# A change to a kernel

A Trainium2 kernel in raw Bass. Each change is traced through the code before it is run; then its result is given, and at the end why.

## The inputs

From the reference program:

~~~python
kernel_name = 'mk_macaron_d1_jaxref_r8_ea4a94'
~~~

The reference program's inputs, by name, type and shape:

~~~text
L0_attn_x: float32 [4, 1024, 128]
L0_attn_w_down_q: float32 [64, 128]
L0_attn_w_down_kv: float32 [64, 128]
L0_attn_w_up_q: float32 [1024, 64]
L0_attn_w_up_k: float32 [1024, 64]
L0_attn_w_up_v: float32 [1024, 64]
L0_attn_w_out: float32 [128, 1024]
L0_attn_ln_scale: float32 [128]
L0_attn_ln_bias: float32 [128]
L0_ffn_Wg: float32 [8, 128, 128]
L0_ffn_Wu: float32 [8, 128, 128]
L0_ffn_Wd: float32 [8, 128, 128]
L0_ffn_Wr: float32 [128, 8]
L0_ffn_temperature: float32 [1]
~~~

## The kernel

This version passes the check below. Parts that the changes do not touch are left out, as marked.

~~~python
from contextlib import ExitStack
import numpy as np
import concourse.bass as bass
from concourse import mybir
F32 = mybir.dt.float32
F16 = mybir.dt.float16
ALU = mybir.AluOpType
ACT = mybir.ActivationFunctionType
AX = mybir.AxisListType
B, S, D = 4, 1024, 128
H, DH = 16, 64
E, I = 8, 128
P = 128
# ... lines 14 to 16 left out
TB = S // P
PAIRS = H // 2
UNITS = B * PAIRS
EPS = 1e-5
ZONE_LOW = float(0.5 - np.log(4.0 / 3.0))
CENTER = float(1.0 / np.e)
Z_LOW = float(np.log(ZONE_LOW / (1.0 - ZONE_LOW)))
# ... lines 24 to 37 left out
def build(nc, x, wg, wu, wd, wr, temp, wdq, wdkv, wup_in, wuv, wo, lns, lnb, rope, out):
    with ExitStack() as ctx:
        def sb(name, shape, dt=F32):
            return ctx.enter_context(nc.sbuf_tensor(name, shape, dt))
        def sem(name):
            return ctx.enter_context(nc.semaphore(name))
        ps = ctx.enter_context(nc.psum_tensor("ps", [P, 8, 512], F32))
        xg = sb("xg", [P, B + 2, TB, D])
# ... lines 46 to 55 stand in the diff
        GT = (B + 2) * TB
        stat6 = sb("stat6", [P, 2, TB, 6])
        mean, var, m_sum, m_dif, v_sum = (sb(n, [P, 2, TB]) for n in ("mean", "var", "mean_sum", "mean_dif", "var_sum"))
        tanh_bias = sb("tanh_bias", [P, 2])
        rs0, rs1, root_tmp, rstd, nmr, rstd2, rr, nmrr, rstd_1 = (
            sb(n, [P, GT]) for n in ("var_eps", "minus_half_var", "root_tmp", "rstd", "minus_mean_rstd", "rstd2", "rstd_both",
# ... lines 62 to 68 left out
        wd2 = sb("wd2", [P, 2, 3, P], F16)
        lnsb = sb("lnsb", [P, 2])
        cs = sb("cs", [P, 2, S])
        big = 26 * 1024
        area = sb("area", [P, big])
        area_at = [0]
        def carve(n, dt=F32):
            words = n if dt is F32 else n // 2
            a = area[:, area_at[0]:area_at[0] + words]
# ... lines 78 to 86 stand in the diff
        st_dn = carve(2 * P)
        st_r = carve(E)
        staging_end = area_at[0]
        s_x = [sem(f"x_loaded_{n}") for n in range(B)]
        s_w = [sem(n + "_loaded") for n in ("wr", "wg", "wu", "wd")]
        s_up, s_small, s_rope = sem("up_w_loaded"), sem("small_loaded"), sem("rope_loaded")
        s_id, s_idz, s_c0 = sem("ident_ready"), sem("ident_zeroed"), sem("consts_ready")
        s_hi, s_lo, s_wc = sem("w_hi_done"), sem("w_lo_done"), sem("wc_product")
        s_wch, s_wcr = sem("wc_hi_done"), sem("wc_read")
        s_uph, s_upl, s_dnh, s_dnl = sem("up_hi_done"), sem("up_lo_done"), sem("down_hi_done"), sem("down_lo_done")
# ... lines 97 to 103 stand in the diff
            load_x(0)
            sp.dma_start(st_r, wr).then_inc(s_w[0], 16)
# ... lines 106 to 112 stand in the diff
            sp.dma_start(cs[:], rope).then_inc(s_rope, 16)
        def load_scalar(act):
            act.dma_start(st_v.rearrange("p (j r) -> p j r", j=PAIRS), wuv.rearrange("(j p) r -> p j r", p=P)).then_inc(s_small, 16)
            act.dma_start(st_o.rearrange("p (j d) -> p j d", j=PAIRS), wo.rearrange("(j p) d -> p j d", p=P)).then_inc(s_small, 16)
            act.dma_start(rtemp[:, 0:1], temp.rearrange("(p a) -> p a", a=1).broadcast_to([P, 1])).then_inc(s_small, 16)
# ... lines 118 to 121 left out
        def high_halves(act):
            for n, (src, hi, _) in enumerate(split):
                act.wait_ge(s_w[n], 16)
                nc.scalar.copy(hi, src).then_inc(s_hi, 1)
        def low_halves(pool):
            for n, (src, hi, lo) in enumerate(split):
                pool.wait_ge(s_w[n], 16)
                pool.wait_ge(s_hi, n + 1)
                nc.gpsimd.tensor_tensor(lo, src, hi, ALU.subtract).then_inc(s_lo, 1)
        def identities(pool):
            nc.gpsimd.memset(ident[:], 0.0).then_inc(s_idz, 1)
            nc.gpsimd.memset(ident16[:], 0.0).then_inc(s_idz, 1)
            pool.wait_ge(s_idz, 2)
            for m in (ident, ident16):
# ... lines 136 to 142 stand in the diff
            nc.vector.memset(tanh_bias[:, 1:2], (0.5 - CENTER) * 0.5 / 0.3).then_inc(s_c0, 1)
            for e in range(E):
                nc.vector.memset(rev[:, e:e + 1], float(E - e)).then_inc(s_c0, 1)
            nc.vector.memset(xg[:, 0], 0.0).then_inc(s_c0, 1)
            nc.vector.memset(xg[:, B + 1], 0.0).then_inc(s_c0, 1)
        def latent_out_product(pe):
            pe.wait_ge(s_small, 112)
            for hh in range(2):
                rows = slice(64 * hh, 64 * hh + 64)
# ... lines 152 to 157 left out
        def latent_out_high(act):
            act.wait_ge(s_wc, 1)
            for rows, js, bank in wc_parts:
                nc.scalar.copy(wc_hi[rows, js, :], ps[rows, bank, :].rearrange("p (j d) -> p j d", d=D)).then_inc(s_wch, 1)
        def latent_out_low(v):
            for n, (rows, js, bank) in enumerate(wc_parts):
                v.wait_ge(s_wch, n + 1)
                nc.vector.tensor_tensor(wc_lo[rows, js, :], ps[rows, bank, :].rearrange("p (j d) -> p j d", d=D),
                                        wc_hi[rows, js, :], ALU.subtract).then_inc(s_wcr, 1)
        def up_high(act, w):
            act.wait_ge(s_up, 16)
            nc.scalar.copy(wup[:, w, 0, :], st_up[:, w, :]).then_inc(s_uph, 1)
        def up_low(pool, n):
            w, cols = n // 2, slice(512 * (n % 2), 512 * (n % 2) + 512)
            pool.wait_ge(s_uph, w + 1)
            nc.gpsimd.tensor_tensor(wup[:, w, 1, cols], st_up[:, w, cols], wup[:, w, 0, cols], ALU.subtract).then_inc(s_upl, 1)
        def down_high(act, n):
            k, r = n // 2, n % 2
            nc.scalar.copy(wd2[:, k, 0, 64 * r:64 * r + 64], st_dn[:, 64 * k:64 * k + 64]).then_inc(s_dnh, 1)
        def down_low(v, n):
            k, r = n // 2, n % 2
            v.wait_ge(s_dnh, n + 1)
            nc.vector.tensor_tensor(wd2[:, k, 1, 64 * r:64 * r + 64], st_dn[:, 64 * k:64 * k + 64],
                                    wd2[:, k, 0, 64 * r:64 * r + 64], ALU.subtract).then_inc(s_dnl, 1)
# ... lines 182 to 190 left out
        def chain(v, s, p, count):
            at = [0]
            def link(make, back=1):
                done = p * count + (at[0] + 1 - back)
                if done > 0:
                    v.wait_ge(s, done)
# ... lines 197 to 199 left out
        def norm(v, g, s_chain, s_done, twice=False):
            count = NORM2_LINKS if twice else NORM_LINKS
            link, at = chain(v, s_chain, g, count)
            at_g = bass.ds(g * TB, TB)
            v_e, m_h, rt, tm, nm, rt2, both, nmb, plus1 = (
                t[:, at_g] for t in (rs0, rs1, rstd, root_tmp, nmr, rstd2, rr, nmrr, rstd_1))
            kind = 1 if twice else 0
            m_, var_, ms, md, vs = (t[:, kind, :] for t in (mean, var, m_sum, m_dif, v_sum))
            m_e, v_e_, m_o, v_o_ = (stat6[:, kind, :, c] for c in (1, 2, 4, 5))
            def stats(n):
                xj = xg[:, bass.ds(g, 1), n, :].rearrange("p b d -> p (b d)")
                at[0] += 1
                nc.vector.bn_stats(stat6[:, kind, n, :], xj).then_inc(s_chain, 1)
            made = [lambda: nc.vector.tensor_tensor(ms, m_e, m_o, ALU.add),
                    lambda: nc.vector.tensor_tensor(md, m_e, m_o, ALU.subtract),
                    lambda: nc.vector.tensor_tensor(vs, v_e_, v_o_, ALU.add),
                    lambda: nc.vector.scalar_tensor_tensor(md, md, 0.25, md, ALU.mult, ALU.mult),
                    lambda: nc.vector.tensor_scalar(m_, ms, 0.5, None, ALU.mult),
                    lambda: nc.vector.scalar_tensor_tensor(var_, vs, 1.0 / D, md, ALU.mult, ALU.add)]
            backs = [1, 2, 3, 2, 2, 2]
            made.append(lambda: nc.vector.tensor_scalar(v_e, var_, EPS, None, ALU.add))
            inverse_root(made.append, v_e, m_h, rt, tm)
            if twice:
                made += [lambda: nc.vector.tensor_tensor(v_e, var_, rt, ALU.mult),
                         lambda: nc.vector.tensor_tensor(v_e, v_e, rt, ALU.mult),
                         lambda: nc.vector.tensor_scalar(v_e, v_e, EPS, None, ALU.add)]
                inverse_root(made.append, v_e, m_h, rt2, tm)
                made += [lambda: nc.vector.tensor_tensor(both, rt, rt2, ALU.mult),
                         lambda: nc.vector.scalar_tensor_tensor(nmb, m_, -1.0, both, ALU.mult, ALU.mult)]
            def last():
                assert at[0] == count, at
                v.wait_ge(s_chain, g * count + count)
                if twice:
                    nc.vector.tensor_scalar(plus1, rt, 1.0, None, ALU.add)
                nc.vector.scalar_tensor_tensor(nm, m_, -1.0, rt, ALU.mult, ALU.mult).then_inc(s_done, 1)
            backs += [1] * (len(made) - len(backs))
            return ([lambda n=n: stats(n) for n in range(TB)]
                    + [lambda make=make, back=back: link(make, back) for make, back in zip(made, backs)] + [last])
# ... lines 238 to 243 left out
        s_qz = sem("qk_zeroed")
# ... lines 245 to 274 left out
        s_op = sem("latents_loaded")
        s_cv, s_wcc, s_wu = ([sem(f"{n}_loaded_{k}") for k in range(2)] for n in ("cv", "wc", "wu"))
        s_mf, s_mr = sem("misc_filled"), sem("misc_read")
        s_rc, s_rh, s_rl = sem("rotated_sum"), sem("rotated_hi"), sem("rotated_lo")
        s_sq, s_sk = sem("q_stacked"), sem("k_stacked")
        s_mch, s_m16, s_mrow = sem("max_chain"), sem("max_f16"), sem("max_row_stored")
        s_s, s_e32, s_e16 = sem("scores"), sem("exp_f32"), sem("exp_hi")
        s_pd, s_pp = sem("p_lo_dve"), sem("p_lo_pool")
        s_pv, s_rs, s_cx = sem("pv"), sem("row_sums_inverted"), sem("context")
        s_oh = sem("context_T_hi")
        def latents_of(sp, w):
            b_ = w // PAIRS
            sp.dma_start(lat[:, 0, :], cq_t[:, bass.ds(b_ * S, S)]).then_inc(s_op, 16)
            sp.dma_start(lat[:, 1, :], ckv_t[:, bass.ds(b_ * S, S)]).then_inc(s_op, 16)
# ... lines 289 to 292 left out
        def latent_rows(sp, w, slot):
            sp.dma_start(cv_cur[:, slot].rearrange("p t r -> p (t r)"),
                         cv_all[:].rearrange("p t r -> p (t r)")[:, bass.ds((w // PAIRS) * (TB * CV), TB * CV)]).then_inc(s_cv[slot], 16)
        def out_weights(sp, w, slot):
            j_ = w % PAIRS
            sp.dma_start(wc_cur[:, slot, 0, :], wc_hi[:].rearrange("p j d -> p (j d)")[:, bass.ds(j_ * D, D)]).then_inc(s_wcc[slot], 16)
            sp.dma_start(wc_cur[:, slot, 1, :], wc_lo[:].rearrange("p j d -> p (j d)")[:, bass.ds(j_ * D, D)]).then_inc(s_wcc[slot], 16)
        def ffn(name):
# ... lines 301 to 350 stand in the diff
                    def transpose(p, a):
                        pe.wait_ge(s_xn, 2 * p + (a + 1))
                        if a == 1:
                            pe.wait_ge(s_xlo, 2 * p + 1)
                        elif p > 0:
                            pe.wait_ge(s_y, 2 * p - 1)
                        for j in range(4):
                            last = nc.tensor.transpose(ps[:, 7, P * j:P * j + P], xn[:, a, j, :], ident[:])
                        last.then_inc(s_xT, 1)
                    def router(p):
                        pe.wait_ge(s_xlo, 2 * p + 2)
                        for j in range(TB):
                            cols = bass.ds(p * S + P * j, P)
                            for k, (a, b) in enumerate(((xt_hi, wr_hi), (xt_hi, wr_lo), (xt_lo, wr_hi))):
                                last = nc.tensor.matmul(ps[:, 7, E * j:E * j + E], a[:, cols], b[:],
                                                        start=(j == 0 and k == 0), stop=(k == 2), skip_group_check=True)
                        last.then_inc(s_z, 1)
                    def weight_rows(p, a):
                        if a == 0:
                            pe.wait_ge(s_routed, p + 1)
                            if p > 0:
                                pe.wait_ge(s_y, 2 * p)
# ... lines 373 to 399 stand in the diff
                            pe.wait_ge(s_wt, 2 * t + 2)
                        if k == E:
                            if last_turn:
# ... lines 403 to 418 stand in the diff
                            i = t * 16 + k
                            t2, k2 = (t, k + 2) if k < 14 else (t + 1, k - 14)
                            ahead = k < 14 or not last
                            if ahead:
                                gate_up(i + 2, t2, k2)
                            if not last and k == 5:
                                router(t + 1)
# ... lines 426 to 438 stand in the diff
                        pe.wait_ge(s_lo, 1)
# ... lines 440 to 454 stand in the diff
                    def normed(p, a):
                        act.wait_ge(s_rstd, p + 1)
                        if p > 0:
                            act.wait_ge(s_xT, 2 * p + (a - 1))
                        for j in range(4):
                            n = 4 * a + j
                            xj = xg[:, bass.ds(p + 1, 1), n, :].rearrange("p b d -> p (b d)")
                            at_n = bass.ds((p + 1) * TB + n, 1)
                            last = nc.scalar.activation(xn[:, a, j, :], xj, ACT.Identity, scale=rstd[:, at_n], bias=nmr[:, at_n])
                        last.then_inc(s_xn, 1)
                    def hi(p, a):
                        act.wait_ge(s_xT, 2 * p + (a + 1))
                        nc.scalar.copy(xt_hi[:, bass.ds(p * S + 512 * a, 512)], ps[:, 7, :]).then_inc(s_xhi, 1)
# ... lines 468 to 470 left out
                    def tanh_dist(p):
# ... lines 472 to 474 left out
                            nc.scalar.activation(t01[:, m], th_, ACT.Tanh, scale=0.5 * 0.5 / width,
                                                 bias=tanh_bias[:, m:m + 1]).then_inc(s_tt, 1)
                        act.wait_ge(s_tt, 2 * p + 2)
# ... lines 478 to 497 stand in the diff
                                if k in (2, 4):
                                    hi(t + 1, (k - 2) // 2)
# ... lines 500 to 512 stand in the diff
                    normed(0, 1)
                    hi(0, 0)
                    hi(0, 1)
                    if first:
                        high_halves(act)
                        act.wait_ge(s_c0, 2)
                    tanh_z(0)
# ... lines 520 to 526 stand in the diff
                    turns(turn)
                @block.gpsimd
                def _(pool):
# ... lines 530 to 547 stand in the diff
                    def lo(p, a):
                        v.wait_ge(s_xhi, 2 * p + (a + 1))
                        cols = bass.ds(p * S + 512 * a, 512)
                        nc.vector.tensor_tensor(xt_lo[:, cols], ps[:, 7, :], xt_hi[:, cols], ALU.subtract).then_inc(s_xlo, 1)
                    def logits(p):
                        v.wait_ge(s_z, p + 1)
                        nc.vector.tensor_scalar(z, ps[:, 7, 0:TB * E].rearrange("p (t e) -> p t e", e=E), rtemp[:, 0:1],
                                                None, ALU.mult).then_inc(s_zr, 1)
                    def wide(t):
                        return t.unsqueeze(2).broadcast_to([P, TB, E])
                    def flat(t):
                        return t.rearrange("p t e -> p (t e)")
                    def route(p):
# ... lines 561 to 567 stand in the diff
                            parts.append(lambda: link(make, back))
                        parts.append(lambda: v.wait_ge(s_ex, p + 1))
                        do(lambda: ts(abs01, abs01, 0.5, None, ALU.add))
                        do(lambda: nc.vector.reciprocal(ex, abs01))
# ... lines 572 to 578 stand in the diff
                        do(lambda: tr(r0, w, AX.X, ALU.add), 2)
                        do(lambda: tr(r3, t0, AX.X, ALU.max), 2)
                        do(lambda: ts(r1, r0, 1e-8, None, ALU.is_lt), 2)
                        do(lambda: tt(oh, t0, wide(r3), ALU.is_equal), 2)
                        do(lambda: stt(fbm, oh, -4.0, fb_all, ALU.mult, ALU.add))
                        do(lambda: tr(r4, fbm, AX.X, ALU.max))
                        do(lambda: tt(fb, fb_all, wide(r1), ALU.mult), 2)
                        do(lambda: tt(t1, fbm, wide(r4), ALU.is_equal), 2)
                        do(lambda: tt(t1, t1, idx, ALU.mult))
                        do(lambda: tr(r5, t1, AX.X, ALU.max))
                        do(lambda: tt(t1, t1, wide(r5), ALU.is_equal))
                        do(lambda: tt(oh, oh, t1, ALU.add))
                        do(lambda: tt(fb, fb, oh, ALU.mult))
                        do(lambda: tt(w, w, fb, ALU.add))
# ... lines 593 to 605 stand in the diff
                        y_ = ps[:, 6 + a, :].rearrange("p (t d) -> p t d", d=D)
                        nc.vector.scalar_tensor_tensor(xq, y_, 0.5, xq, ALU.mult, ALU.add).then_inc(s_y, 1)
                    def turn(t, last):
# ... lines 609 to 611 left out
                        after_[9].append(lambda: add_y(t, 0))
                        if not last:
                            between[3].append(lambda: lo(t + 1, 0))
# ... lines 615 to 622 stand in the diff
                                            if parts:
                                                part_list[k].append(parts.pop(0))
                                assert not parts, len(parts)
                        if first:
                            parts = norm(v, t + 0, s_an, s_ann, True)
                            for k in range(1, 16):
                                mine, others = [parts.pop(0) for _ in range(min(3, len(parts)))], after_[k]
                                after_[k] = []
                                if k == 1:
                                    after_[k].append(others.pop(0))
# ... lines 633 to 636 left out
                            assert not parts
                        if first and last:
                            for k in range(4):
                                after_[9 + k].append(lambda k=k: down_low(v, k))
                            for k in range(13):
# ... lines 642 to 659 stand in the diff
                    v.sem_inc(s_ch, NORM_LINKS)
                    for f in norm(v, 1, s_ch, s_rstd):
                        f()
                    if first:
# ... lines 664 to 670 left out
                    nc.vector.memset(ps[:, 7, :], 0.0).then_inc(s_y0, 1)
# ... lines 672 to 689 left out
        s_out = sem("out_written")
        s_an, s_ann = sem("attention_norm_chain"), sem("attention_norms")
# ... lines 692 to 698 left out
        s_yr, s_yn, s_yT = sem("y_residual"), sem("yn_done"), sem("yT_done")
        s_h32, s_hhi, s_hlo = sem("h32_done"), sem("hT_hi"), sem("hT_lo")
        s_lat, s_lhi, s_llo = sem("latents_product"), sem("latents_hi"), sem("latents_lo")
        with nc.Block() as block:
# ... lines 703 to 712 left out
            def _(v):
# ... lines 714 to 718 left out
                for q in range(NQ + 1):
                    some_norm(3)
                    if q < NQ:
# ... lines 722 to 724 left out
                        nc.vector.tensor_scalar(h32[:, q % 2, :], ps[:, q % 2, :], lnsb[:, 0:1], lnsb[:, 1:2],
                                                ALU.mult, ALU.add).then_inc(s_h32, 1)
                        some_norm(3)
                        v.wait_ge(s_yn, q + 1)
                        for n in range(4 * q, 4 * q + 4):
                            nc.vector.tensor_scalar(xs[:, n, :], xs[:, n, :], rstd_1[:, TB + n:TB + n + 1], nmr[:, TB + n:TB + n + 1],
                                                    ALU.mult, ALU.add).then_inc(s_yr, 1)
                            some_norm(1)
                    if q >= 1:
                        p, cols, bank = q - 1, slice(512 * q - 512, 512 * q), 2 + 3 * ((q - 1) % 2)
                        for k, dst in enumerate((cq_t, ckv_t)):
                            v.wait_ge(s_lhi, 3 * p + k + 1)
                            nc.vector.tensor_tensor(dst[64:128, cols], ps[64:128, bank + k, :], dst[64:128, cols],
                                                    ALU.subtract).then_inc(s_llo, 1)
                        v.wait_ge(s_lhi, 3 * p + 3)
                        cvt = cv_all[:, 4 * p:4 * p + 4, :]
                        nc.vector.tensor_tensor(cvt[:, :, DH + 1:CV], ps[:, bank + 2, 0:256].rearrange("p (t r) -> p t r", r=DH),
                                                cvt[:, :, 0:DH], ALU.subtract).then_inc(s_llo, 1)
            @block.gpsimd
            def _(pool):
                for q in range(NQ):
# ... lines 746 to 749 left out
                    nc.gpsimd.tensor_tensor(hh_lo[:, q % 2, :], h32[:, q % 2, :], hh_hi[:, q % 2, :],
                                            ALU.subtract).then_inc(s_hlo, 1)
            @block.scalar
            def _(act):
                def normed(q):
                    if q >= 2:
                        act.wait_ge(s_yT, q - 1)
                    if q == NQ - 2:
                        act.wait_ge(s_ann, B + 1)
# ... lines 759 to 763 left out
                def latents(q):
                    cols, bank = slice(512 * q, 512 * q + 512), 2 + 3 * (q % 2)
                    for k, dst in enumerate((cq_t, ckv_t)):
                        act.wait_ge(s_lat, 3 * q + k + 1)
                        nc.scalar.copy(dst[:, cols], ps[:, bank + k, :]).then_inc(s_lhi, 1)
                    act.wait_ge(s_lat, 3 * q + 3)
                    nc.scalar.copy(cv_all[:, 4 * q:4 * q + 4, 0:DH],
                                   ps[:, bank + 2, 0:256].rearrange("p (t r) -> p t r", r=DH)).then_inc(s_lhi, 1)
                normed(0)
                for q in range(NQ):
# ... lines 774 to 778 left out
                    nc.scalar.copy(hh_hi[:, q % 2, :], h32[:, q % 2, :]).then_inc(s_hhi, 1)
# ... lines 780 to 783 left out
            def _(pe):
# ... lines 785 to 792 left out
                for q in range(NQ):
                    if q + 1 < NQ:
                        transposes(q + 1)
                    bank = 2 + 3 * (q % 2)
# ... lines 797 to 804 left out
                    for j in range(4):
                        cols = slice(P * j, P * j + P)
# ... lines 807 to 822 left out
        before = [letters[c].pop(0) for c in "rrrrrrrrssssaaaaaassaaaaaassaaaambbbbbbbb"]
        assert not any(letters.values())
        read_before = {item: n + 1 for n, item in enumerate(before)}
        after = [("OT", -1, 0, 0), ("OT", -1, 0, 1), ("OP", -1, 0, 0), ("OP", -1, 0, 1)]
# ... lines 827 to 838 left out
        with nc.Block() as block:
            @block.tensor
            def _(pe):
                def misc(item, u, k, n, par, ot_read=None):
                    kind, off, hd, i = item
                    w, slot = u + off, (k + off) % 2
                    bank = ps[:, 6 + par, :]
# ... lines 846 to 889 left out
                def pv(u, k, s, kk):
# ... lines 891 to 899 left out
                    for j in range(4):
                        c = 512 * kk + P * j
                        o = ps[:, 4 + (s // 4) % 2, (DH + 1) * j:(DH + 1) * (j + 1)]
                        first = kt == 0 and j == 0
                        nc.tensor.matmul(o, p_hi[:, s % 4, c:c + P], cv_cur[:, k, kt, 0:DH + 1], start=first, stop=False,
                                         skip_group_check=True)
# ... lines 906 to 910 left out
                def prologue():
                    pe.sem_inc(s_pv, 3)
# ... lines 913 to 942 left out
            def _(v):
                def misc(item, u, k, n, par):
                    kind, off, hd, i = item
                    w = u + off
                    bank = ps[:, 6 + par, :]
                    v.wait_ge(s_mf, n + 1)
                    if kind == "R":
# ... lines 950 to 952 left out
                        nc.vector.tensor_tensor((ra, rb)[sw][:, c % 2, :], bank, cs[:, sw, 512 * half_:512 * half_ + 512],
                                                ALU.mult).then_inc(s_mr, 1)
                    elif kind == "A":
                        qt, kh = i // 2, i % 2
                        nc.vector.tensor_reduce(mx[:, hd, kh, qt:qt + 1], bank, AX.X, ALU.max).then_inc(s_mr, 1)
                        if i == 15:
# ... lines 959 to 961 left out
                            nc.vector.tensor_scalar(m16[:, hd, :], mm[:, hd, :], 1.0 / MAX_SCALE, None, ALU.mult).then_inc(s_m16, 1)
                    elif kind == "M":
                        if w > 0:
                            v.wait_ge(s_mrow, (w * 2 + hd) * 16)
                        nc.vector.tensor_copy(mt[0:8, hd, :], bank[0:8, 0:P]).then_inc(s_mr, 1)
                    elif kind == "OT":
                        v.wait_ge(s_oh, u * 2 + (i + 1))
                        c_ = slice(4 * i, 4 * i + 4)
                        nc.vector.tensor_tensor(cxt_lo[:, c_, :], bank.rearrange("p (t n) -> p t n", t=4), cxt_hi[:, c_, :],
                                                ALU.subtract).then_inc(s_mr, 1)
                    else:
                        grp = (u + (off + PAIRS)) // PAIRS
                        xo = xg[:, bass.ds(grp, 1), 4 * i:4 * i + 4, :].rearrange("p b t d -> p (b t) d")
                        nc.vector.tensor_tensor(xo, xo, bank.rearrange("p (t d) -> p t d", d=D), ALU.add).then_inc(s_mr, 1)
# ... lines 976 to 1017 left out
            def _(act):
# ... lines 1019 to 1033 left out
                def context_hi(i, n, par):
                    act.wait_ge(s_mf, n + 1)
                    bank = ps[:, 6 + par, :].rearrange("p (t n) -> p t n", t=4)
# ... lines 1037 to 1092 left out
            def _(sp):
                def stack(w, slot):
                    for kind, done in ((0, s_sq), (2, s_sk)):
                        for sm in (s_rh, s_rl):
                            sp.wait_ge(sm, w * 4 + (kind + 2))
                        for hd in range(2):
                            rows = slice(64 * hd, 64 * hd + 64)
# ... lines 1100 to 1152 left out
~~~

## The check

Each version is built for the chip and then run in the instruction-level simulator with its race detector on. The run must end, and the outputs must be finite and agree with the reference within bounds. A version can fail by a data race, a semaphore race, a deadlock, NaN or inf, wrong values, a read of memory that it has not written, or a refusal by the build. The simulator fills memory that was never written with NaN and refuses most reads of bytes that still belong to an earlier tile. The race detector takes semaphore waits and drains, with what follows from them, as order. Queue order serves between TensorE's matmuls and transposes, except in the row-tile case below; on another engine it does not order a compute instruction's write after an earlier compute instruction's read, whatever the distance. It also counts as data races, when nothing orders them, two engines on one PSUM bank and 32-partition quadrant, reads included; two matmuls from different row tiles of one tiling mode into one bank and quadrant; and two Pool instructions in which different Q7 cores both read or both write the same 16 partitions, the cores being counted from each operand's start partition. A wait on an engine's compute instruction covers its earlier compute instructions. Most reads of SBUF or PSUM bytes last written under another tensor's name are refused, padding included.

## Change 1, to the kernel above

~~~diff
--- before.py
+++ after.py
@@ -46,10 +46,10 @@
         xs = xg[:, 1:B + 1].rearrange("p b t d -> p (b t) d")
         ident = sb("ident", [P, P])
         ident16 = sb("ident16", [P, P], F16)
-        rows_sum = sb("rows_sum", [P, E], F16)
         xt_hi = sb("xt_hi", [P, T], F16)
         xt_lo = sb("xt_lo", [P, T], F16)
-        w_ffn = {n: (sb(n + "_hi", [P, E, P], F16), sb(n + "_lo", [P, E, P], F16)) for n in ("wg", "wu", "wd")}
+        w_ffn = {n: (sb(n + "_hi", [P, E, P], F16), sb(n + "_lo", [P, E, P], F16)) for n in ("wg", "wu")}
+        wd32 = sb("wd32", [P, E, P])
         wr_hi, wr_lo = sb("wr_hi", [P, E], F16), sb("wr_lo", [P, E], F16)
         rtemp = sb("rtemp", [P, 1])
         rev = sb("rev", [P, E])
@@ -78,9 +78,9 @@
             area_at[0] += words
             assert area_at[0] <= big, area_at
             return a if dt is F32 else a.bitcast(dt)
-        FFN_WORDS = 9 * 1024
+        FFN_WORDS, RING = 9 * 1024, 4
         area_at[0] = FFN_WORDS
-        st = {n: carve(E * P) for n in ("wg", "wu", "wd")}
+        st = {n: carve(E * P) for n in ("wg", "wu")}
         st_up = carve(4 * H * DH).rearrange("p (w n) -> p w n", w=4)
         st_v = carve(PAIRS * DH)
         st_o = carve(PAIRS * D)
@@ -97,7 +97,7 @@
         s_rt = sem("rtemp_done")
         x_v = x.rearrange("(n p) d -> p n d", p=P)
         split = [(st_r, wr_hi[:], wr_lo[:])] + [(st[n], *(t[:].rearrange("p e i -> p (e i)") for t in w_ffn[n]))
-                                                for n in ("wg", "wu", "wd")]
+                                                for n in ("wg", "wu")]
         def load_sync(sp):
             def load_x(c):
                 sp.dma_start(xs[:, 8 * c:8 * c + 8, :], x_v[:, 8 * c:8 * c + 8, :]).then_inc(s_x[c], 16)
@@ -106,7 +106,7 @@
             sp.dma_start(st["wg"].rearrange("p (e i) -> p e i", e=E), wg.rearrange("e d i -> d e i")).then_inc(s_w[1], 16)
             sp.dma_start(st["wu"].rearrange("p (e i) -> p e i", e=E), wu.rearrange("e d i -> d e i")).then_inc(s_w[2], 16)
             load_x(1)
-            sp.dma_start(st["wd"].rearrange("p (e i) -> p e i", e=E), wd.rearrange("e i d -> i e d")).then_inc(s_w[3], 16)
+            sp.dma_start(wd32[:], wd.rearrange("e i d -> i e d")).then_inc(s_w[3], 16)
             load_x(2)
             load_x(3)
             sp.dma_start(st_up, wup_in).then_inc(s_up, 16)
@@ -136,7 +136,6 @@
                 nc.gpsimd.affine_select(out=m[:], in_=m[:], compare_op=ALU.not_equal, fill=1.0, base=0,
                                         pattern=[[-1, P]], channel_multiplier=1).then_inc(s_id, 1)
             pool.wait_ge(s_id, 2)
-            nc.gpsimd.tensor_tensor(rows_sum[:], ident16[:, 0:E], ident16[:, E:2 * E], ALU.add).then_inc(s_id, 1)
             nc.gpsimd.memset(cv_all[:, :, DH:DH + 1], 1.0).then_inc(s_c0, 1)
         def constants(v):
             nc.vector.memset(tanh_bias[:, 0:1], (0.5 - CENTER) * 0.5 / 0.1).then_inc(s_c0, 1)
@@ -301,50 +300,60 @@
             area_at[0] = 0
             xn = carve(2 * 512).rearrange("p (s j d) -> p s j d", s=2, j=4)
             gate = carve(2 * 512).rearrange("p (s n) -> p s n", s=2)
-            gu = carve(2 * 512).rearrange("p (s n) -> p s n", s=2)
+            gw = carve(2 * 512).rearrange("p (s n) -> p s n", s=2)
             hw = carve(2 * 512).rearrange("p (s n) -> p s n", s=2)
-            h_hi = carve(2 * 512, F16).rearrange("p (s n) -> p s n", s=2)
-            h_lo = carve(2 * 512, F16).rearrange("p (s n) -> p s n", s=2)
-            wt = carve(2 * 512, F16).rearrange("p (s n) -> p s n", s=2)
+            w_rows = carve(2 * 2 * 512).rearrange("p (t a n) -> p t a n", t=2, a=2)
+            w_all = carve(RING * 512).rearrange("p (s n) -> p s n", s=RING)
             z, th, w, fb, t0, t1, oh, fbm = (
                 carve(TB * E).rearrange("p (t e) -> p t e", e=E) for _ in range(8))
             t01 = carve(2 * TB * E).rearrange("p (a n) -> p a n", a=2)
             ex = carve(2 * TB * E).rearrange("p (a n) -> p a n", a=2)
             abs01 = carve(2 * TB * E).rearrange("p (a n) -> p a n", a=2)
             r0, r1, r2, r3, r4, r5, r6, r7 = (carve(TB) for _ in range(8))
-            whl = carve(TB * 2 * E, F16).rearrange("p (t h e) -> p t h e", h=2, e=E)
             assert area_at[0] <= FFN_WORDS
             first = name == "f1"
             s_ch, s_rstd = sem(name + "_norm_chain"), sem(name + "_rstd")
             s_xn, s_xT, s_xhi, s_xlo = (sem(name + n) for n in ("_xn", "_xT", "_xT_hi", "_xT_lo"))
             s_z, s_zr, s_th, s_tt, s_ex = (sem(name + n) for n in ("_logits", "_logits_read", "_tanh", "_tanh_dist", "_abs_tanh"))
             s_rc, s_routed = sem(name + "_route_chain"), sem(name + "_route_done")
-            s_wr, s_wt, s_wz = sem(name + "_w_rows"), sem(name + "_w_rows_stored"), sem(name + "_w_rows_zeroed")
-            s_g, s_u, s_wb = (sem(name + n) for n in ("_gate", "_up", "_wbcast"))
-            s_si, s_gu, s_hw = sem(name + "_silu"), sem(name + "_gate_up"), sem(name + "_h")
-            s_hh, s_hl, s_dn = sem(name + "_h_hi"), sem(name + "_h_lo"), sem(name + "_down")
+            s_wr, s_wt = sem(name + "_w_rows"), sem(name + "_w_rows_stored")
+            s_wa = [sem(f"{name}_w_on_all_{n}") for n in range(RING)]
+            s_g, s_u = (sem(name + n) for n in ("_gate", "_up"))
+            s_si, s_gw, s_hw = sem(name + "_silu"), sem(name + "_gate_weighted"), sem(name + "_h")
+            s_dn = sem(name + "_down")
             s_y0, s_y = sem(name + "_y_zeroed"), sem(name + "_y_added")
-            (g_hi, g_lo), (u_hi, u_lo), (d_hi, d_lo) = (w_ffn[n] for n in ("wg", "wu", "wd"))
-            ROUTE_LINKS = 27
+            (g_hi, g_lo), (u_hi, u_lo) = (w_ffn[n] for n in ("wg", "wu"))
+            ROUTE_LINKS = 25
             def turns(body):
                 for t in range(B):
                     body(t, t == B - 1)
             with nc.Block() as block:
                 @block.sync
                 def _(sp):
+                    o_v = out.rearrange("(n p) d -> p n d", p=P)
+                    def weights_to_all(i, t, k):
+                        if k % E == 0:
+                            sp.wait_ge(s_wt, 2 * t + (k // E + 1))
+                        if i >= RING:
+                            sp.wait_ge(s_gw, i - (RING - 1))
+                        row = w_rows[k % E:k % E + 1, t % 2, k // E, :]
+                        sp.dma_start(w_all[:, i % RING, :], row.unsqueeze(1).broadcast_to([1, P, 512])).then_inc(s_wa[i % RING], 16)
+                    def write_out(n0, n1, added):
+                        sp.wait_ge(s_y, added)
+                        sp.dma_start(o_v[:, n0:n1, :], xs[:, n0:n1, :]).then_inc(s_out, 16)
+                    def turn(t, last):
+                        for k in range(16):
+                            weights_to_all(t * 16 + k, t, k)
+                            if not first and t > 0 and k == 8:
+                                write_out(TB * (t - 1), TB * t, 2 * t + 1)
                     if first:
                         load_sync(sp)
+                    turns(turn)
+                    if first:
                         sp.wait_ge(s_rope, 16)
                     else:
-                        o_v = out.rearrange("(n p) d -> p n d", p=P)
-                        for b_ in range(B):
-                            for a in range(2):
-                                if b_ < B - 1 and a == 0:
-                                    continue
-                                sp.wait_ge(s_y, 2 * b_ + (3 if a else 2))
-                                n0 = TB * b_ + (4 * a if b_ == B - 1 else 0)
-                                n1 = TB * b_ + 4 * (a + 1)
-                                sp.dma_start(o_v[:, n0:n1, :], xs[:, n0:n1, :]).then_inc(s_out, 16)
+                        write_out(TB * (B - 1), TB * (B - 1) + 4, 2 * B)
+                        write_out(TB * (B - 1) + 4, TB * B, 2 * B + 1)
                         sp.wait_ge(s_out, (B + 1) * 16)
                 @block.tensor
                 def _(pe):
@@ -373,27 +382,18 @@
                         else:
                             pe.wait_ge(s_wt, 2 * p + 1)
                         for j in range(4):
-                            last = nc.tensor.matmul(ps[0:2 * E, 6, P * j:P * j + P],
-                                                    whl[:, 4 * a + j].rearrange("p h e -> p (h e)"), ident16[:],
-                                                    start=(j == 0), stop=True, skip_group_check=True)
+                            last = nc.tensor.transpose(ps[0:E, 6, P * j:P * j + P], w[:, 4 * a + j, :], ident[:])
                         last.then_inc(s_wr, 1)
                     def gate_up(i, t, k):
                         e, b = k % E, k % 2
                         cols = bass.ds(t * S + 512 * (k // E), 512)
-                        for w_h, w_l, bank, read, done in ((g_hi, g_lo, 0, s_si, s_g), (u_hi, u_lo, 2, s_gu, s_u)):
+                        for w_h, w_l, bank, read, done in ((g_hi, g_lo, 0, s_si, s_g), (u_hi, u_lo, 2, s_hw, s_u)):
                             if not (t == 0 and k < 2):
-                                pe.wait_ge(read, i - 1 if read is s_si else i)
+                                pe.wait_ge(read, i - 1)
                             o = ps[:, bank + b, :]
                             nc.tensor.matmul(o, w_h[:, e, :], xt_hi[:, cols], start=True, stop=False)
                             nc.tensor.matmul(o, w_h[:, e, :], xt_lo[:, cols], start=False, stop=False)
                             nc.tensor.matmul(o, w_l[:, e, :], xt_hi[:, cols], start=False, stop=True).then_inc(done, 1)
-                    def weight(i, t, k):
-                        if not (t == 0 and k < 2):
-                            pe.wait_ge(s_hw, i - 1)
-                        if k % E == 0:
-                            pe.wait_ge(s_wt, 2 * t + (k // E + 1))
-                        nc.tensor.matmul(ps[:, 4 + k % 2, :], rows_sum[:, k % E:k % E + 1].broadcast_to([P, P]),
-                                         wt[:, k // E, :], start=True, stop=True).then_inc(s_wb, 1)
                     def down(i, t, k, last_turn):
                         e, b = k % E, k % 2
                         if k == 0:
@@ -403,16 +403,10 @@
                                 pe.wait_ge(s_y, 2 * t + 1)
                             else:
                                 pe.wait_ge(s_zr, t + 2)
-                        pe.wait_ge(s_hh, i + 1)
-                        pe.wait_ge(s_hl, i + 3)
+                        pe.wait_ge(s_hw, i + 1)
                         for j in range(4):
-                            o = ps[:, 6 + k // E, P * j:P * j + P]
-                            cols = slice(P * j, P * j + P)
-                            nc.tensor.matmul(o, h_hi[:, b, cols], d_hi[:, e, :], start=(e == 0 and j == 0), stop=False,
-                                             skip_group_check=True)
-                            nc.tensor.matmul(o, h_hi[:, b, cols], d_lo[:, e, :], start=False, stop=False, skip_group_check=True)
-                            last = nc.tensor.matmul(o, h_lo[:, b, cols], d_hi[:, e, :], start=False, stop=(e == E - 1),
-                                                    skip_group_check=True)
+                            last = nc.tensor.matmul(ps[:, 6 + k // E, P * j:P * j + P], hw[:, b, P * j:P * j + P], wd32[:, e, :],
+                                                    start=(e == 0 and j == 0), stop=(e == E - 1), skip_group_check=True)
                         last.then_inc(s_dn, 1)
                     def turn(t, last):
                         for k in range(16):
@@ -426,13 +420,11 @@
                             down(i, t, k, last)
                             if not last and k in (1, 3):
                                 transpose(t + 1, (k - 1) // 2)
-                            if not last and k in (13, 14):
-                                weight_rows(t + 1, k - 13)
-                            if ahead:
-                                weight(i + 2, t2, k2)
+                            if not last and k in (11, 12):
+                                weight_rows(t + 1, k - 11)
                     pe.sem_inc(s_dn, 2)
                     if first:
-                        pe.wait_ge(s_id, 3)
+                        pe.wait_ge(s_id, 2)
                     transpose(0, 0)
                     transpose(0, 1)
                     if first:
@@ -440,15 +432,13 @@
                     router(0)
                     if first:
                         latent_out_product(pe)
-                        pe.wait_ge(s_lo, 4)
+                        pe.wait_ge(s_lo, 3)
+                        pe.wait_ge(s_w[3], 16)
                         pe.wait_ge(s_wcr, len(wc_parts))
                     gate_up(0, 0, 0)
                     gate_up(1, 0, 1)
                     weight_rows(0, 0)
                     weight_rows(0, 1)
-                    pe.wait_ge(s_wz, 1)
-                    weight(0, 0, 0)
-                    weight(1, 0, 1)
                     turns(turn)
                 @block.scalar
                 def _(act):
@@ -478,20 +468,19 @@
                         nc.scalar.activation(abs01, t01, ACT.Abs, scale=0.5).then_inc(s_ex, 1)
                     def rows(p, a):
                         act.wait_ge(s_wr, 2 * p + (a + 1))
-                        nc.scalar.copy(wt[0:2 * E, a, :], ps[0:2 * E, 6, :]).then_inc(s_wt, 1)
+                        nc.scalar.copy(w_rows[0:E, p % 2, a, :], ps[0:E, 6, :]).then_inc(s_wt, 1)
                     def silu(i, t, k):
                         act.wait_ge(s_g, i + 1)
-                        if not (t == 0 and k == 0):
-                            act.wait_ge(s_gu, i)
+                        if i >= 2:
+                            act.wait_ge(s_gw, i - 1)
                         nc.scalar.activation(gate[:, k % 2, :], ps[:, k % 2, :], ACT.Silu).then_inc(s_si, 1)
                     def turn(t, last):
                         for k in range(16):
                             i = t * 16 + k
                             if not (last and k == 15):
                                 silu(i + 1, *((t, k + 1) if k < 15 else (t + 1, 0)))
-                            act.wait_ge(s_hw, i + 1)
-                            act.wait_ge(s_dn, i + 1)
-                            nc.scalar.copy(h_hi[:, k % 2, :], hw[:, k % 2, :]).then_inc(s_hh, 1)
+                            if first and k == 9:
+                                up_high(act, t)
                             if not last:
                                 if k in (0, 1):
                                     normed(t + 1, k)
@@ -500,13 +489,11 @@
                                 if k == 6:
                                     tanh_z(t + 1)
                                     tanh_dist(t + 1)
-                                if k in (14, 15):
-                                    rows(t + 1, k - 14)
+                                if k in (11, 12):
+                                    rows(t + 1, k - 11)
                             elif first:
-                                if k in (1, 3, 5, 7):
-                                    up_high(act, k // 2)
-                                if k in (8, 9, 10, 11):
-                                    down_high(act, k - 8)
+                                if k in (4, 5, 6, 7):
+                                    down_high(act, k - 4)
                     if first:
                         load_scalar(act)
                     normed(0, 0)
@@ -520,7 +507,6 @@
                     tanh_dist(0)
                     if first:
                         latent_out_high(act)
-                    act.wait_ge(s_wz, 1)
                     silu(0, 0, 0)
                     rows(0, 0)
                     rows(0, 1)
@@ -530,18 +516,18 @@
                     def turn(t, last):
                         for k in range(16):
                             i = t * 16 + k
-                            pool.wait_ge(s_hh, i + 1)
-                            pool.wait_ge(s_dn, i + 1)
-                            nc.gpsimd.tensor_tensor(h_lo[:, k % 2, :], hw[:, k % 2, :], h_hi[:, k % 2, :],
-                                                    ALU.subtract).then_inc(s_hl, 1)
-                            if first and last and 3 <= k < 11:
-                                up_low(pool, k - 3)
+                            pool.wait_ge(s_si, i + 1)
+                            pool.wait_ge(s_wa[i % RING], 16 * (i // RING + 1))
+                            if i >= 2:
+                                pool.wait_ge(s_hw, i - 1)
+                            nc.gpsimd.tensor_tensor(gw[:, k % 2, :], gate[:, k % 2, :], w_all[:, i % RING, :],
+                                                    ALU.mult).then_inc(s_gw, 1)
+                            if first and k in (11, 13):
+                                up_low(pool, 2 * t + (k - 11) // 2)
                     if first:
                         identities(pool)
-                    nc.gpsimd.memset(wt, 0.0).then_inc(s_wz, 1)
                     if first:
                         low_halves(pool)
-                    pool.sem_inc(s_hl, 2)
                     turns(turn)
                 @block.vector
                 def _(v):
@@ -561,7 +547,7 @@
                         link, at = chain(v, s_rc, p, ROUTE_LINKS)
                         tt, stt, ts, tr = (nc.vector.tensor_tensor, nc.vector.scalar_tensor_tensor,
                                            nc.vector.tensor_scalar, nc.vector.tensor_reduce)
-                        w_all, fb_all = (ex[:, m].rearrange("p (t e) -> p t e", e=E) for m in range(2))
+                        zone, fb_all = (ex[:, m].rearrange("p (t e) -> p t e", e=E) for m in range(2))
                         idx = rev[:].unsqueeze(1).broadcast_to([P, TB, E])
                         parts = []
                         def do(make, back=1):
@@ -572,7 +558,7 @@
                         do(lambda: ts(ex, ex, -1.0, None, ALU.add))
                         parts.append(lambda: v.wait_ge(s_zr, p + 1))
                         do(lambda: tr(r2, fb_all, AX.X, ALU.max))
-                        do(lambda: stt(w, z, Z_LOW, w_all, ALU.is_ge, ALU.mult), 2)
+                        do(lambda: stt(w, z, Z_LOW, zone, ALU.is_ge, ALU.mult), 2)
                         do(lambda: tt(t0, fb_all, wide(r2), ALU.is_equal), 2)
                         do(lambda: stt(w, z, 0.0, w, ALU.is_le, ALU.mult), 2)
                         do(lambda: tt(t0, t0, idx, ALU.mult), 2)
@@ -593,13 +579,11 @@
                         do(lambda: tr(r6, w, AX.X, ALU.add))
                         do(lambda: ts(r6, r6, 1e-8, None, ALU.max))
                         do(lambda: nc.vector.reciprocal(r7, r6))
-                        do(lambda: tt(w, w, wide(r7), ALU.mult))
-                        do(lambda: nc.vector.tensor_copy(whl[:, :, 0, :], w))
-                        def low_half():
+                        def normalized():
                             assert at[0] == ROUTE_LINKS, at
                             v.wait_ge(s_rc, p * ROUTE_LINKS + ROUTE_LINKS)
-                            tt(whl[:, :, 1, :], w, whl[:, :, 0, :], ALU.subtract).then_inc(s_routed, 1)
-                        return parts + [low_half]
+                            tt(w, w, wide(r7), ALU.mult).then_inc(s_routed, 1)
+                        return parts + [normalized]
                     def add_y(t, a):
                         v.wait_ge(s_dn, t * 16 + (10 if a == 0 else 2))
                         xq = xg[:, bass.ds(t + (1 - a), 1), 4 * a:4 * a + 4, :].rearrange("p b t d -> p (b t) d")
@@ -615,8 +599,8 @@
                             between[5].append(lambda: lo(t + 1, 1))
                             after_[6].append(lambda: logits(t + 1))
                             for parts, n_between, n_after in (
-                                    (norm(v, t + 3, s_ch, s_rstd), {k: 1 for k in (2, 3, 4, 5, 6, 7, 14, 15)}, {k: 4 for k in range(2, 8)}),
-                                    (route(t + 1), {k: 1 for k in range(8, 13)}, {k: 5 for k in range(8, 13)})):
+                                    (norm(v, t + 3, s_ch, s_rstd), {}, {2: 5, 3: 5, 4: 5, 5: 5, 11: 4, 12: 4, 13: 4}),
+                                    (route(t + 1), {}, {k: 8 for k in range(7, 11)})):
                                 for k in range(16):
                                     for part_list, count in ((between, n_between), (after_, n_after)):
                                         for _ in range(count.get(k, 0)):
@@ -642,18 +626,14 @@
                                 after_[2 + k].append(lambda k=k: clear(v, k))
                         for k in range(16):
                             i, b = t * 16 + k, k % 2
-                            v.wait_ge(s_si, i + 1)
-                            v.wait_ge(s_u, i + 1)
-                            nc.vector.tensor_tensor(gu[:, b, :], gate[:, b, :], ps[:, 2 + b, :], ALU.mult).then_inc(s_gu, 1)
                             for f in between[k]:
                                 f()
-                            v.wait_ge(s_gu, i + 2)
-                            v.wait_ge(s_wb, i + 1)
-                            v.wait_ge(s_hl, i + 1)
-                            nc.vector.tensor_tensor(hw[:, b, :], gu[:, b, :], ps[:, 4 + b, :], ALU.mult).then_inc(s_hw, 1)
+                            v.wait_ge(s_gw, i + 1)
+                            v.wait_ge(s_u, i + 1)
+                            v.wait_ge(s_dn, i + 1)
+                            nc.vector.tensor_tensor(hw[:, b, :], gw[:, b, :], ps[:, 2 + b, :], ALU.mult).then_inc(s_hw, 1)
                             for f in after_[k]:
                                 f()
-                    v.sem_inc(s_gu, 1)
                     if first:
                         constants(v)
                         v.wait_ge(s_x[0], 16)
~~~

### Trace

1. The diff, in order.
 - Buffers: `rows_sum` and the fp16 `wd` pair go, `wd32` comes. Staging loses `st["wd"]`, `split` has three entries, and `wd` is loaded straight into `wd32` on `s_w[3]`.
 - Pool: the `rows_sum` instruction goes, so `s_id` ends at 2.
 - FFN area: `gw`, `w_rows` and a four-slot `w_all` replace `gu`, `h_hi`, `h_lo`, `wt` and `whl`. `s_wa[0..3]` and `s_gw` are new, and `ROUTE_LINKS` is 25.
 - SP broadcasts weight rows and writes output batches.
 - PE: `weight_rows` becomes transposes into bank 6 at k = 11, 12; `weight` goes; `down` is fp32; `gate_up` waits on `s_hw`.
 - ACT: the `h_hi` copy goes, and `rows`, `up_high` and `down_high` move.
 - Pool makes `gw`. DVE makes only `hw`, with norm and route work re-spread.

2. Space. In words: xn, gate, gw, hw 4 × 1024; `w_rows` 2048; `w_all` 2048; eight of 64 = 512; three of 128 = 384; r0..r7 64. The sum is 9152, under `FFN_WORDS` = 9216. `wd32` is 4096 bytes per partition, as the removed pair was. Staging shrinks by 1024 words. Space closes.

3. Loads. `split` numbers wr, wg, wu as 0, 1, 2, so `s_lo` reaches 3, and PE waits `s_lo` 3. `wd32` is covered by `pe.wait_ge(s_w[3], 16)` before any `down`. PE waits `s_id` 2, and both identities increment it once each. These counts agree.

4. Is the `w_all` ring safe? Trip i = 0: SP waits `s_wt` 1 and writes slot 0; Pool waits `s_wa[0]` 16. Trip i = 4: SP waits `s_gw` 1, so the Pool read of slot 0 has ended; Pool then waits `s_wa[0]` 32. Trip 63: slot 3, `s_gw` 60, threshold 16 × 16 = 256. Each semaphore has one DMA in flight, because its next DMA follows a `s_gw` whose instruction waited for the previous one. The Trainium skill asks for one semaphore per in-flight slot, and the code has it.

5. Row source and meaning. `rows` puts expert e on partition e, columns 128j + p, from `w[p, 4a+j, e]`. The DMA for k takes partition `k % E`, half `k // E`, which matches the token columns `512 * (k // E)` of `gate_up`. The source has shape [1, 128, 512] with a zero step and the destination [128, 512]; both hold the same elements in the same order, and a source may repeat. How the builder compares those two shapes is not shown.

6. Can `rows(t+1)` overwrite rows that a DMA still reads? Parity p % 2 was last read in turn t-1. ACT reaches k = 11 of turn t after `silu` waits on `s_gw` of turn t, and Pool had waited for every `s_wa` of turn t-1. The read is ordered.

7. The product chain. Pool i reads gate after `s_si` i+1 and writes `gw[i%2]` after `s_hw` i-1, meaning hw(i-2) has read that slot. `silu(i)` waits `s_gw` i-1, so gw(i-2) has read gate. hw(i) waits `s_gw` i+1, `s_u` i+1 and `s_dn` i+1; with the preload of 2, downs through i-2 are over. `gate_up(i)` waits `s_si` and `s_hw` at i-1, so banks b and 2+b are free. At i = 0 and 1 no earlier trip exists. At i = 63, hw needs `s_dn` 64, meaning 62 downs, and those are issued. DVE has one PSUM input and Pool has none.

8. Bank 6. `weight_rows(t+1, 0)` at k = 11 waits `s_routed` t+2 and `s_y` 2t+2, which is `add_y(t, 0)` in `after_[9]`. `a == 1` waits `s_wt` 2p+1, given by ACT at k = 11. The next turn's `down` at k = 0 waits `s_wt` 2t+2 for its own t. PE, ACT and DVE are separated. The transposes are fp32 in, fp32 identity, output [8, 128], and the following `start=True` clears the bits. Next route's writes of `w` follow DVE waits on later PE instructions.

9. Do the moved parts deadlock? In turn t: transpose 0 at PE k = 1 needs normed 0 at ACT k = 0; hi 0 at ACT k = 2; lo 0 before hw 3; transpose 1 at PE k = 3 after hw 3; hi 1 at ACT k = 4; lo 1 before hw 5; `gate_up(7)` then router at PE k = 5, after hw 5; logits after hw 6; tanh at ACT k = 6, after silu 7; route after hw 7 to 10. hw 7 needs only silu 7 and `gate_up(7)`, both issued before those points. `weight_rows` at PE k = 11 follows, `rows` at ACT k = 11 after silu 12, whose `gate_up` PE issued at k = 10. No cycle appears.

10. Counts in the lists. Norm formerly had 8 + 24 = 32 slots and now has 20 + 12 = 32. Route dropped two links, so 25, and formerly filled at most 30 slots; it now has 32. `normalized` is the extra part in place of `low_half`. The asserts close. The interleaving with the second norm is partly left out, but its `mine` lists are unaltered.

11. ACT lost its waits on `s_hw` and `s_dn`. `abs01` and `t01` are rewritten after `s_zr` of the next turn, issued by DVE after the previous route. `xn` has its own `s_xT` wait. `down_high` reads `st_dn` after `latent_out_high`, which follows PE's wait `s_small` 112. `up_high(t)` waits `s_up`; Pool's `up_low` n = 2t, 2t+1 waits `s_uph` t+1, given at ACT k = 9. The declaration of `wup` is left out.

12. Output. At t = 1, 2, 3, k = 8, SP waits `s_y` 2t+1, by when batch t-1 has both halves; `add_y(t, 1)` does not depend on that SP wait. The last two wait 8 and 9. Five DMAs give 80 = (B + 1) × 16. `down` in fp32 multiplies [i, token] by [i, d], the same sum as before without the split.

13. Weighing. No ordering, count or value fault was found. The riskiest new access is the broadcast into `w_all`, closed by `sp.wait_ge(s_gw, i - (RING - 1))` and Pool's `s_wa` wait; the builder's view of its shape is the main residue. The forecast is a pass.

Verdict before the run: it passes the check (chance of passing: 83 in 100).

### Result

The version failed with a data race.

~~~text
RaceCondition: Single-core race (core 0)
READ(xg) without proper synchronization with prior op WRITE(xg) which is DVE instruction #104, but this READ is only synchronized with DVE instructions through #102.
Prior Instruction I-2061 : DVE TensorScalarPtr wait:S[f1_down]>=2 out=[dt.float32@xg_set+512:[[6144, 128], [1, 512]]] in=[dt.float32@ps_set+3584:[[4096, 128], [1, 512]], 0.5, dt.float32@xg_set+512:[[6144, 128], [1, 512]]] op0=AluOpType.mult reverse0=False op1=AluOpType.add reverse1=False apply_transpose=False is_tensor_scalar_addr=False is_scalar_tensor_tensor=True is_tensor_tensor_scan=False negate_second_output=False  update:S[f1_y_added]++1
Current Instruction I-2072 : DVE BNStats out=[dt.float32@stat6_set+72:[[96, 128], [1, 6]]] in=[dt.float32@xg_set+512:[[6144, 128], [1, 128]]]  update:S[attention_norm_chain]++1
~~~

## Trying a fix

The write is DVE #104, `add_y(0, 1)`: wait `f1_down` 2, bank 7 (3584), `xg` group 0 from row 4 (512). The read is `stats(4)` of the second norm: `stat6` offset 48 + 24 = 72. Slices of three put it in trip 2; `add_y` likely follows hw(1). Removing `v.wait_ge(s_gu, i + 2)`, DVE's wait on its own `gu`, set this off: it had covered the previous trip's lists. Now hw(2) waits `s_gw`, `s_u` and `s_dn` 3, all reaching back only to hw(0), likely #102. The repair can order each trip's lists after everything DVE issued in earlier trips. A wait on `s_hw` just after hw does this for all lists, reused norm and route scratch included; a `s_y` wait would mend only this pair.

~~~diff
--- before.py
+++ after.py
@@ -633,4 +633,5 @@
                             v.wait_ge(s_dn, i + 1)
                             nc.vector.tensor_tensor(hw[:, b, :], gw[:, b, :], ps[:, 2 + b, :], ALU.mult).then_inc(s_hw, 1)
+                            v.wait_ge(s_hw, i + 1)
                             for f in after_[k]:
                                 f()
~~~

At trip 2 the new wait asks for `s_hw` 3, which hw(2) itself supplies, so it covers #104 before `stats(4)`. It adds no increment, space or dependence on another engine, and cannot close a cycle. Each `after_` list now sees all earlier trips ended, and each `between` list sees at least the previous hw. The remaining risk is a second fault hidden behind this one, chiefly in the left-out `clear` placement, the shifted staging, or numerical bounds. Chance of passing: 84 in 100.

The patched version passed the check.

The pass confirms the cure: hw(2) comes after `add_y(0, 1)` and before the read, and DVE waits for it. The patched version was not run on a chip. It orders more than this race needs: all trips of both blocks wait, though `norm(v, t + 0, ...)` runs only in f1. "a `s_y` wait would mend only this pair" is too narrow: such a wait covers earlier DVE instructions too. "does this for all lists" holds for the `after_` lists alone: by this wait a `between` list is ordered after the previous trip's hw, not after that trip's `after_` list. The placement of `clear` is printed, as `after_[2 + k].append(lambda k=k: clear(v, k))`; only its body is left out.

## Why change 1 failed

The check decides it: queue order does not serve between two Vector instructions, but a wait on one covers its earlier ones. Before the change gu(2) was issued after `add_y`, and `v.wait_ge(s_gu, i + 2)` waited for it: value 4, preload 1 plus three.

On a chip the Trainium skill (Vector engine) measures stale same-engine reads, but says one intervening DVE op removes them. Here `stats(0)` to `stats(2)` and hw(2) lie between, so likely only the checker objects; not run there.

The trace in hindsight. Step 7 traced the new waits without asking what the removed wait on `s_gu` had ordered. Step 10 then closed the second norm with "its `mine` lists are unaltered", assuming that unaltered order on the queue stays safe. Step 12 treated `add_y(t, 1)` only for the output DMA. Step 9's "hw 7 needs only silu 7 and `gate_up(7)`" is also too short: hw 7 waits `s_gw` 8 and `s_dn` 8 too, so gw(7) and down(5), and PE issues down(5) after the router; its finding of no cycle still holds, since the router needs only `lo` 1, which comes before hw 5. Step 13's forecast of a pass was wrong, and so was its choice of the `w_all` broadcast as the main risk: the racing pair, `add_y(0, 1)` and `stats(4)`, is code that the change left as it was.

The printed code showed nearly all; the place of `add_y(t, 1)` in the lists is in left-out lines and is inferred from the message and from the passes before the change and with the patch: `add_y` writes group `t + (1 - a)`, which for a = 1 is group t; `norm(v, t + 0, ...)` reads group t, three parts per trip from k = 1; and `stats` has no wait of its own. The PE wait `s_y` 2t+1 before the transpose returns to DVE only at trip 3, through `lo`.

The other counts recheck: the space sum 9152, the ring, the slots and the 80 of the output stand.

To carry over. When a change removes an engine's wait on its own semaphore, and queue order does not serve on that engine, list every earlier access of the engine that the wait ordered before a later conflicting one, writes after reads and after writes included, and trace how far back the remaining waits reach.
